# Cross-attention blocks followed by top-8 routed, capacity-limited expert feed-forward

A Trainium2 kernel in raw Bass, and a series of changes to it. Each change is traced through the code, then its result is given.

Each engine runs its own software-pipelined loop over the attention blocks, in which PE fills PSUM, ACT and DVE drain it, and Pool scatters routing entries into the `lists` tensor in DRAM. A second phase walks `nq` expert steps: Pool gathers token rows into `xg`, PE transposes them with `t_rows`, and the takes copy them to `xgt`. PE then runs the gate/up and down products with a block count chosen from `filled`, and Pool adds the results to the output rows by indirect DMA. Ordering is by hand-counted semaphores, such as `gt_full` and `gt_free` around the transposes, `gathered` for the gathers, `pool_order` for chained Pool work and `lists_out` for the scatters.

## The inputs

The reference program's inputs, by name, type and shape:

~~~text
x: float32 [16, 256, 1024]
ctx_512: float32 [16, 256, 256]
g_xattn: float32 [1]
g_ffn: float32 [1]
L0_ffn_w_cls: float32 [64, 1024]
L0_ffn_bias: float32 [64]
L0_ffn_w_gate_up: float32 [32, 1024, 1024]
L0_ffn_w_down: float32 [32, 512, 1024]
~~~

## The kernel

This version passes the check below. Parts that the changes do not touch are left out, as marked.

~~~python
from contextlib import ExitStack
import concourse.bass as bass
from concourse import mybir
F32 = mybir.dt.float32
F16 = mybir.dt.float16
I32 = mybir.dt.int32
U32 = mybir.dt.uint32
ALU = mybir.AluOpType
ACT = mybir.ActivationFunctionType
AXX = mybir.AxisListType.X
P = 128
D = 32
G = 4
KV = 8
NH = G * KV
S = 256
T2 = S // P
H = NH * D
KB = H // P
NROUTED = 32
NALL = 64
TOPK = 8
CAP = 512
CT = CAP // P
FF = 512
FB = FF // P
ROUTE_SCALE = 1.5
LN_EPS = 1e-5
ROUTE_EPS = 1e-20
XS_SCALE = 64.0
C_SCALE = 16.0
W_SCALE = 256.0
A_SCALE = 32.0
M_SCALE = 32768.0
VW = 2 * D
NO_SLOT = float(1 << 20)
FILLS = ["M1", "Q0", "L", "Q1", "M0", "Q2", "C", "Q3"]
Q_SLOT = {3: 0, 4: 1, 6: 2}
CHUNKS = FB + 2
HALF = 1024
BLOCK_ORDER = (1, 2, 3, 0)
Y_BANK = (4, 0, 2, 4)
FREE = 2
Y_FREE = 8
LATE_BATCHES = 4
class Tally:
    def __init__(self, engine, sem, base=0):
        self.engine, self.sem, self.base, self.n = engine, sem, base, 0
    def add(self, instruction):
        instruction.then_inc(self.sem, 1)
        self.n += 1
        return self.base + self.n
    def wait(self, value=None):
        self.engine.wait_ge(self.sem, self.base + self.n if value is None else value)
    def close(self, steps):
        assert self.n == steps, (self.n, steps)
def gated_block_kernel(nc, x, ctx_512, g_xattn, g_ffn, w_cls, bias, w_gate_up, w_down, out, nb=16, ne=NROUTED):
# ... lines 58 to 66 left out
    pairs = nc.dram_tensor("pairs", [ntok, 2 * H], F16).ap()
    lists = nc.dram_tensor("lists", [(NROUTED + 1) * CAP, 2], I32).ap()
# ... lines 69 to 71 left out
    with ExitStack() as whole:
        stack = [whole]
        def sb(name, shape, dt=F32):
            return stack[-1].enter_context(nc.sbuf_tensor(name, shape, dt))
        def sem(name):
            return whole.enter_context(nc.semaphore(name))
        psum = whole.enter_context(nc.psum_tensor("psum", [P, 8, 512], F32))
# ... lines 79 to 181 left out
        X_BANK = (5, 7)
# ... lines 183 to 195 left out
        lists_set = sem("lists_set")
        lists_out = [sem("lists_out0"), sem("lists_out1")]
        w_in = [sem(f"w_in{i}") for i in range(CHUNKS)]
        slots_in = [sem("slots_in0"), sem("slots_in1")]
        gslots_in = [sem("gslots_in0"), sem("gslots_in1")]
        gathered = sem("gathered")
        first_in = [sem(f"first_in{c}") for c in range(CT)]
        filled_set = sem("filled_set")
        xg_clear = sem("xg_clear")
        added = sem("added")
        consts = sem("consts")
        dve_order = sem("dve_order")
        pool_order = sem("pool_order")
        setup_dve = sem("setup_dve")
        setup_act = sem("setup_act")
        wc_t = sem("wc_t")
        var_ready = sem("var_ready")
        rstd_ready = sem("rstd_ready")
        nmr_ready = sem("nmr_ready")
# ... lines 215 to 243 left out
        def on(b, lag):
            return not isinstance(b, int) or 0 <= b + lag < nb
        def at_step(b, n):
            return isinstance(b, int) and b == n
# ... lines 248 to 254 left out
        def of_p(b, name):
            return nth_fill(b - 1, name)
        def of_q(b, name):
            return nth_fill(b - 2, name)
# ... lines 259 to 266 left out
        def x_bank(name, b):
            n = nth_fill(b, name) if isinstance(b, int) else nth_fill(2, name)
            return n % 2
        def before(name, b):
            if isinstance(b, int):
                return (nth_fill(b, name) - 1) // 2
            return (nth_fill(2, name) - 1) // 2 + len(FILLS) // 2 * (b - 2)
        def step_p(b, name):
            return b if name == "M1" else b - 1
        def step_r(b, name):
            return b + 2
# ... lines 278 to 281 left out
        def loops(eng, step, hinted=None, lead=3):
            for b in range(-2, lead):
                step(b, b % 2)
            trips = (nb - 3 - lead) // 2
            with (nc.Fori(0, trips, engines=[hinted], hint_back_edge=True) if hinted else eng.Fori(0, trips)) as i:
                step(2 * i + lead, 1)
                step(2 * i + lead + 1, 0)
            for b in range(nb - 3, nb + 3):
                step(b, b % 2)
        def early(b):
            return isinstance(b, int) and b >= nb
# ... lines 293 to 296 left out
        def is_first(b):
            return isinstance(b, int) and b == 0
        def loops2(eng, step):
            step(0, 0, False)
            step(1, 1, False)
            trips = (nq - 4) // 2
            with eng.Fori(0, trips) as i:
                step(2 * i + 2, 0, False)
                step(2 * i + 3, 1, False)
            for e in range(2 * trips + 2, nq):
                step(e, e % 2, e == nq - 1)
# ... lines 308 to 463 left out
            def step2(e, par, last):
                if is_first(e):
                    for i in range(CHUNKS):
                        weights(1, i)
                    for half_out in lists_out:
                        sp.wait_ge(half_out, 8 * T2 * TOPK * (nb - 2))
                    sp.wait_ge(first_out, 2 * 16 * T2)
                    get_gslots(1, 1)
                    sp.dma_start(slots[:, 1], lists_v[1]).then_inc(slots_in[1], 16)
                    for half_out in lists_out:
                        sp.wait_ge(half_out, 8 * T2 * TOPK * nb)
                    get_gslots(2, 0)
                    return
                if not last:
                    for i in (0, 1, 2):
                        weights(e + 1, i)
                if not isinstance(e, int) or e + 2 < nq:
                    get_gslots(e + 2, par)
                if not last:
                    for i in (3, FB, FB + 1):
                        weights(e + 1, i)
# ... lines 485 to 487 left out
        def _(pool):
# ... lines 489 to 527 left out
            def low_q(b, k):
                taken, n = q_taken(b, f"Q{k}")
                pool.wait_ge(taken, n)
                pool.tensor_tensor(ql[:, k // 2, 2 * (k % 2):2 * (k % 2) + 2], qf[:, k % 2],
                                   qh[:, k // 2, 2 * (k % 2):2 * (k % 2) + 2], ALU.subtract).then_inc(qlo_ready, 1)
            def max_pairs(b, hf):
                pool.wait_ge(s_free, 32 * b + 16 * (hf + 1))
# ... lines 535 to 537 left out
                chain(pool.tensor_copy(mpair[:, hf, :, 0, :], mneg[:]))
                pool.tensor_tensor(mpair[:, hf, :, 1, :], mneg[:], mpair[:, hf, :, 0, :], ALU.subtract).then_inc(mpair_ready, 1)
            def factors(b):
                pool.wait_ge(mask_ready, b + 1)
# ... lines 542 to 570 left out
            def entries(b, par):
                if b > 1:
                    pool.wait_ge(lists_out[par], 8 * T2 * TOPK * (b - par))
                pool.tensor_scalar(dest[:, par], picked[:, 0], NO_SLOT, None, ALU.add).then_inc(pool_order, 1)
                pool.tensor_copy(entry[:, par, :, 1].bitcast(F32), picked[:, 1]).then_inc(pool_order, 1)
                pool_n[0] += 2
                chain(pool.tensor_copy(entry[:, par, :, 0], token[:].rearrange("p t k -> p (t k)")))
                pool.tensor_scalar(token[:], token[:], float(S), None, ALU.add).then_inc(entry_ready, 1)
            def scatter(b, par, first, last, after=None):
                if b == 0 and first == 0:
                    pool.wait_ge(lists_set, 16)
                pool.wait_ge(entry_ready, b + 1)
                if after is not None:
                    pool.wait_ge(v_full, after)
                for n in range(first, last):
                    pool.indirect_dma_start(
                        out=lists, out_offset=bass.IndirectOffsetOnAxis(ap=dest[:, par, n:n + 1].bitcast(U32), axis=0),
                        in_=entry[:, par, n, :], in_offset=None, bounds_check=(NROUTED + 1) * CAP - 1,
                        oob_is_err=False).then_inc(lists_out[par], 16)
            def scatter_first(b):
                pool.wait_ge(first_ready, b - nb + 3)
                for t in range(T2):
                    pool.indirect_dma_start(
                        out=lists, out_offset=bass.IndirectOffsetOnAxis(ap=dest0[:, b % 2, t:t + 1].bitcast(U32), axis=0),
                        in_=entry0[:, b % 2, t, :], in_offset=None, bounds_check=(NROUTED + 1) * CAP - 1,
                        oob_is_err=False).then_inc(first_out, 16)
            def gather_first():
                pool.wait_ge(gslots_in[0], 16)
                pool.wait_ge(pairs_out, 16 * cut)
                pool.wait_ge(xg_clear, 1)
                chain(pool.tensor_tensor(spare[:, 2:3], spare[:, 3:4], spare[:, 3:4], ALU.mult))
                gather_rows(0, 0)
            def gather_rows(e, par):
                rows = cut * S if is_first(e) else ntok
                for c in range(CT):
                    pool.indirect_dma_start(
                        out=xg[:, c].rearrange("p a h -> p (a h)"), out_offset=None, in_=pairs[0:rows],
                        in_offset=bass.IndirectOffsetOnAxis(ap=gslots[:, par, c, 0:1].bitcast(U32), axis=0),
                        bounds_check=rows - 1, oob_is_err=False).then_inc(first_in[c] if is_first(e) else gathered, 16)
            SHARE = (0, 0, 3, 3, 2, 3, 1, 2)
            LATE = (0, 0, 3, 3, 3, 3, 4, 0)
            def step(b, par):
                for kv in range(KV):
                    if kv == 0 and on(b, -3) and not early(b):
                        picks(b - 3, 0)
                    if kv == 0 and on(b, 2):
                        norm1(b + 2)
                    if kv == 0 and on(b, 0):
                        max_pairs(b, 1)
                    if kv == 0 and on(b, -3) and not early(b):
                        picks(b - 3, 1)
                    if kv == 1 and at_step(b, nb - 1):
                        gather_first()
                    elif kv == 1 and on(b, -4) and not early(b):
                        scatter(b - 4, par, 14, 16, 8 * b + kv - 2)
                    if kv == 1 and on(b, -3) and not early(b):
                        entries(b - 3, 1 - par)
                    if kv == (3 if early(b) or at_step(b, nb - 1) else 4) and on(b, -1):
                        norm2(b - 1)
                    if kv == 5 and on(b, 1):
                        max_pairs(b + 1, 0)
                    if kv in Q_SLOT and on(b, 2):
                        low_q(b + 2, Q_SLOT[kv])
                    if kv == 6 and on(b, -2) and on_pool(b - 2):
                        factors(b - 2)
                    if at_step(b, nb):
                        if kv in (2, 3):
                            scatter(b - 3, 1 - par, 9 * (kv - 2), 9 if kv == 2 else T2 * TOPK)
                    elif at_step(b, nb + 1):
                        if kv == 3:
                            scatter_first(b - 3)
                            scatter(b - 3, 1 - par, 0, 12)
                    elif early(b):
                        if kv == 3:
                            scatter_first(b - 3)
                    elif kv >= 2 and on(b, -3):
                        share = LATE if at_step(b, nb - 1) or at_step(b, nb - 2) else SHARE
                        first = sum(share[:kv])
                        scatter(b - 3, 1 - par, first, first + share[kv], 8 * b + kv - 2)
                    if kv == 7 and on(b, 2):
                        low_q(b + 2, 3)
# ... lines 652 to 654 left out
            def carry_wait(n):
                pool.wait_ge(pool_order, n0 + n)
                pool.tensor_tensor(spare[:, 2:3], spare[:, 3:4], spare[:, 3:4], ALU.mult).then_inc(pool_order, 1)
            pool.wait_ge(pairs_out, 16 * nb)
            pool.wait_ge(x2_out, 16 * nb)
            def gather(e, par):
                pool.wait_ge(gslots_in[par], 8 * e + 16 if par == 0 else 8 * (e + 1))
                pool.wait_ge(gt_full, 8 * e)
                carry_wait(0 if isinstance(e, int) and e == 1 else (CT + 1) * (e - 2) + 1)
                gather_rows(e, par)
            def add(e, par, last):
                pool.wait_ge(slots_in[par], 8 * e + 16 if par == 0 else 8 * (e + 1))
                if not is_first(e):
                    pool.wait_ge(added, 16 * CT * e)
                for i, c in enumerate(BLOCK_ORDER):
                    pool.wait_ge(y_free, 8 * e + 2 * (i + 1) + Y_FREE)
                    carry_wait((CT + 1) * e + i + 2 - (max(0, e + 3 - nq) if isinstance(e, int) else 0))
                    pool.indirect_dma_start(
                        out=o_rows, out_offset=bass.IndirectOffsetOnAxis(ap=slots[:, par, c, 0:1].bitcast(U32), axis=0),
                        in_=ys[:, par, c, :], in_offset=None, bounds_check=ntok - 1, oob_is_err=False,
                        compute_op=ALU.add).then_inc(added, 16)
            def step2(e, par, last):
                if not isinstance(e, int) or e + 2 < nq:
                    gather(e + 2, par)
                add(e, par, last)
            scatter(nb - 2, nb % 2, 12, T2 * TOPK)
            gather(1, 1)
            scatter(nb - 1, 1 - nb % 2, 0, T2 * TOPK)
            for half_out in lists_out:
                pool.wait_ge(half_out, 8 * T2 * TOPK * nb)
            loops2(pool, step2)
            pool.wait_ge(added, 16 * CT * nq)
        @block.scalar
        def _(act):
# ... lines 689 to 846 left out
            TAKES = ((0, 0), (0, 1), (1, 1), (2, 1))
# ... lines 848 to 858 left out
            def step2(e, par, last):
                if is_first(e):
                    silu(0, 2)
                    act_hi(0, 2)
                    dn_hi(0, 1)
                else:
                    silu(e, 0)
                    gu_hi(e, 3, 0)
                    act_hi(e, 0)
                    gu_hi(e, 3, 1)
                    for j in (1, 2):
                        silu(e, j)
                        dn_hi(e, j - 1)
                        act_hi(e, j)
                silu(e, 3)
                act_hi(e, 3)
                act.wait_ge(slots_in[par], 8 * e + 16 if par == 0 else 8 * (e + 1))
                if is_first(e):
                    act.wait_ge(x2_out, 16 * nb)
                    act.wait_ge(pairs_out, 16 * nb)
                for i in range(CT):
                    for n2 in range(2):
                        if is_first(e) and (i, n2) == (CT - 1, 1):
                            for u in range(4, 8):
                                take_second(u)
                        y_out(e, par, i, n2)
                        if is_first(e) and (i, n2) in TAKES:
                            take_second(TAKES.index((i, n2)))
                        if i == 0 and not last:
                            gu_hi(e + 1, 0, n2)
                    if i < 2 and not last:
                        gu_hi(e + 1, 1, i)
                if not last:
                    if not is_first(e):
                        get_slots(e + 1, 1 - par)
                    gu_hi(e + 1, 2, 0)
                    gu_hi(e + 1, 2, 1)
            loops2(act, step2)
        @block.vector
        def _(dve):
            setup = Tally(dve, dve_order)
            def link(ins, tally):
                tally.add(ins)
                tally.wait()
# ... lines 903 to 911 left out
            def router_rows():
                for u in range(2):
                    dve.wait_ge(wc_t, u + 1)
                    dve.tensor_copy(wc[:, :, u, :], ps_w16[:, 0:KB * NALL].rearrange("p (k e) -> p k e", k=KB)).then_inc(setup_dve, 1)
                dve.wait_ge(setup_dve, 5)
            def carry_wait(tally):
                tally.add(dve.memset(spare[:, 0:1], 0.0))
# ... lines 919 to 968 left out
            def low_x(b, t):
                dve.wait_ge(xhi_ready, 4 * b + 2 * t + 2)
                dve.tensor_tensor(xs[:, t, 1], xn[:, t], xs[:, t, 0], ALU.subtract).then_inc(xs_ready, 1)
            def bc(ap, shape):
                return ap.to_broadcast(shape)
            def router_a(b, tally):
# ... lines 975 to 979 left out
                link(dve.tensor_reduce(lmax[:], lg[:], AXX, ALU.max), tally)
                dve.tensor_scalar(lneg[:], lmax[:], -1.0 / (XS_SCALE * W_SCALE), None, ALU.mult).then_inc(lneg_ready, 1)
            def router_b(b, tally):
                dve.wait_ge(lexp_ready, 2 * b + 2)
# ... lines 984 to 990 left out
                for t in range(T2):
                    tally.add(dve.max(top[:, t], biased[:, t]))
                tally.wait()
            def router_i(b, tally):
                if not is_first(b):
                    dve.wait_ge(entry_ready, b)
                tally.wait()
                carry_wait(tally)
                for t in range(T2):
                    tally.add(dve.max_index(topi[:, t], top[:, t], biased[:, t]))
                    tally.add(dve.match_replace(left[:, t], top[:, t], biased[:, t], -1e30))
                tally.wait()
                dve.tensor_tensor(mask[:], left[:], biased[:], ALU.not_equal).then_inc(mask_ready, 1)
                tally.add(dve.tensor_copy(topf[:], topi[:]))
            def router_w(b, tally):
                dve.wait_ge(mask_ready, b + 1)
                tally.wait()
                link(dve.tensor_tensor(wsel[:], score[:], mask[:], ALU.mult), tally)
                tally.add(dve.tensor_reduce(wsum[:, :, 0], wsel[:], AXX, ALU.add))
                tally.add(dve.tensor_reduce(wzero[:, :, 0], wsel[:, :, NROUTED:], AXX, ALU.add))
                tally.wait()
                link(dve.tensor_scalar(wsum[:], wsum[:], ROUTE_EPS, None, ALU.add), tally)
                link(dve.reciprocal(wrec[:], wsum[:]), tally)
# ... lines 1014 to 1018 left out
            def positions(b, tally):
# ... lines 1020 to 1022 left out
                link(dve.tensor_tensor(pos[:], px[:, 0:2], bc(carry[:].unsqueeze(1), [P, T2, NROUTED]), ALU.add), tally)
                dve.tensor_tensor(carry[:], px[:, 2], carry[:], ALU.add).then_inc(x_free[x], 1)
                tally.wait()
                link(dve.tensor_tensor(place[:], pos[:], bc(slot0[:].unsqueeze(1), [P, T2, NROUTED]), ALU.add), tally)
                link(dve.scalar_tensor_tensor(out=place[:], in0=pos[:], scalar=float(CAP), in1=place[:],
                                              op0=ALU.is_lt, op1=ALU.mult), tally)
                dve.tensor_tensor(hot[:].rearrange("p t k e -> p (t k) e"),
                                  bc(iota_e[:].unsqueeze(1), [P, T2 * TOPK, NROUTED]),
                                  bc(topf[:].rearrange("p t k -> p (t k)").unsqueeze(2), [P, T2 * TOPK, NROUTED]),
                                  ALU.is_equal).then_inc(list_ready, 1)
                if isinstance(b, int) and b == cut - 1:
                    dve.wait_ge(x_free[x], before("C", step_r(b, "C")) + 1)
                    tally.add(dve.tensor_scalar(slot0[:, 0:1], carry[:, 0:1], -1.0, float(CAP) - NO_SLOT, ALU.mult, ALU.add))
                    tally.add(dve.tensor_scalar(before_cut[:], carry[0:1, 0:1], float(CAP), None, ALU.min))
                    dve.tensor_copy(filled[:, 0:1], carry[0:1, 0:1]).then_inc(filled_set, 1)
                    tally.wait()
            def first_entries(b, tally):
                dve.wait_ge(list_ready, b + 1)
                tally.wait()
                link(dve.tensor_tensor(spot0[:, b % 2], place[:, :, 0], mask[:, :, 0], ALU.mult), tally)
                tally.add(dve.tensor_scalar(dest0[:, b % 2], spot0[:, b % 2], NO_SLOT, None, ALU.add))
                tally.add(dve.tensor_copy(entry0[:, b % 2, :, 1].bitcast(F32), coef[:, :, 0]))
                link(dve.tensor_copy(entry0[:, b % 2, :, 0], token[:, :, 0]), tally)
                dve.memset(place[:, :, 0:1], 0.0).then_inc(first_ready, 1)
            def entries_a(b, tally):
# ... lines 1048 to 1050 left out
                if not on_pool(b - 1):
                    tally.wait()
                else:
                    dve.wait_ge(entry_ready, b)
# ... lines 1055 to 1057 left out
            def entries_b(b, par, tally):
                tally.wait()
                link(dve.tensor_reduce(picked[:], pick[:].rearrange("p w t k e -> p w (t k) e"), AXX, ALU.add), tally)
                if not (isinstance(b, int) and b < 2):
# ... lines 1062 to 1064 left out
                link(dve.tensor_copy(entry[:, par, :, 0], token[:].rearrange("p t k -> p (t k)")), tally)
                dve.tensor_scalar(token[:], token[:], float(S), None, ALU.add).then_inc(entry_ready, 1)
                dve.wait_ge(entry_ready, b + 1)
            N_A, N_OUT, N_R1, N_R2, N_W, N_R3 = 7, 1, 7, 26, 9, 8
            def own(b):
                return (N_A * on(b, 2) + N_OUT * (3 * on(b, -1) + 5 * on(b, 0))
                        + N_R1 * on(b, -1) + (N_R2 - N_W * on_pool(b - 2)) * on(b, -2) + N_R3 * (on(b, -3) and early(b))
                        + 4 * (on(b, -2) and apart(b - 2)) + 2 * at_step(b, cut + 1))
            def orders(b):
                if isinstance(b, int):
                    return sum(own(i) for i in range(-2, b))
                return orders(3) + own(3) * (b - 3)
            def gu_lo(e, j, h):
                dve.wait_ge(wgu_hi, 2 * FB * e + 2 * j + h + 1)
                dve.scalar_tensor_tensor(out=wgu[:, j, h, 1], in0=wraw[:, j, h * HALF:(h + 1) * HALF], scalar=W_SCALE,
                                         in1=wgu[:, j, h, 0], op0=ALU.mult, op1=ALU.subtract).then_inc(wgu_lo, 1)
            def dn_lo(e, n2):
                dve.wait_ge(wdn_hi, 2 * e + n2 + 1)
                dve.scalar_tensor_tensor(out=wdn[:, n2, 1], in0=wraw[:, FB + n2], scalar=W_SCALE, in1=wdn[:, n2, 0],
                                         op0=ALU.mult, op1=ALU.subtract).then_inc(wdn_lo, 1)
            def take_t(e, u):
                c, part = u // 2, u % 2
                dve.wait_ge(gt_full, 8 * e + u + 1)
                dve.tensor_copy(xgt[:, part, :, c * P:(c + 1) * P],
                                (ps_early16 if is_first(e) else ps_g16)[u % 2].rearrange("p (k t) -> p k t", k=KB)).then_inc(gt_free, 1)
            def gate_up(e, j):
                n = FB * e + j
                dve.wait_ge(gu_full, 2 * n + 2)
                dve.wait_ge(sg_ready, n + 1)
                if not (isinstance(n, int) and n < 2):
                    dve.wait_ge(alo_ready, n - 1)
                dve.scalar_tensor_tensor(out=a32[:, j % 2], in0=ps_gu[:, j % 2, 1],
                                         scalar=A_SCALE / (XS_SCALE * W_SCALE), in1=sg[:, j % 2],
                                         op0=ALU.mult, op1=ALU.mult).then_inc(a32_ready, 1)
            def act_lo(e, j):
                n = FB * e + j
                dve.wait_ge(ahi_ready, n + 1)
                dve.tensor_tensor(apair[:, 1, j], a32[:, j % 2], apair[:, 0, j], ALU.subtract).then_inc(alo_ready, 1)
            def step(b, par):
                tally = Tally(dve, dve_order, orders(b))
# ... lines 1105 to 1109 left out
                for kv in range(KV):
# ... lines 1111 to 1167 left out
                        stats_x(b - 1, 1, tally)
                    if kv == 4 and on(b, -1):
                        norm_shift(1, nth_norm2(b - 1))
                    if kv == 5 and on(b, -2):
                        router_i(b - 2, tally)
                    if kv == 5 and at_step(b, nb):
                        gu_lo(0, 1, 0)
                    if kv == 6 and on(b, -1) or kv == 7 and on(b, -1) and not at_step(b, nb):
                        low_x(b - 1, kv - 6)
                    if 3 <= kv < 7 and at_step(b, nb - 1):
                        take_t(0, 2 * (kv - 3))
                        take_t(0, 2 * (kv - 3) + 1)
                    if kv == 2 and at_step(b, nb + 1):
                        gu_lo(0, 2, 1)
                        gate_up(0, 1)
                        act_lo(0, 1)
                    if kv == 6 and at_step(b, nb + 1):
                        gu_lo(0, 3, 0)
                        gu_lo(0, 3, 1)
                tally.close(own(b))
            loops(dve, step, mybir.EngineType.DVE)
            dve.wait_ge(x_free[x_bank("C", nb + 1)], before("C", nb + 1) + 1)
            dve.tensor_copy(filled[:, 2:], carry[0:1, 1:]).then_inc(filled_set, 1)
            dve.tensor_scalar(filled[:, 1:2], carry[0:1, 0:1], float(CAP), before_cut[:], ALU.min, ALU.subtract).then_inc(filled_set, 1)
            def step2(e, par, last):
                if is_first(e):
                    dn_lo(0, 0)
                    dn_lo(0, 1)
                else:
                    gate_up(e, 0)
                    gu_lo(e, 3, 0)
                    act_lo(e, 0)
                    gu_lo(e, 3, 1)
                    for j in (1, 2):
                        gate_up(e, j)
                        act_lo(e, j)
                        dn_lo(e, j - 1)
                gate_up(e, 3)
                act_lo(e, 3)
                if is_first(e):
                    for h in range(6):
                        gu_lo(1, h // 2, h % 2)
                    return
                if not last:
                    take_t(e + 1, 0)
                    take_t(e + 1, 1)
                    gu_lo(e + 1, 0, 0)
                    take_t(e + 1, 2)
                    gu_lo(e + 1, 0, 1)
                    take_t(e + 1, 3)
                    gu_lo(e + 1, 1, 0)
                    take_t(e + 1, 4)
                    take_t(e + 1, 5)
                    gu_lo(e + 1, 1, 1)
                    take_t(e + 1, 6)
                    take_t(e + 1, 7)
                    gu_lo(e + 1, 2, 0)
                    gu_lo(e + 1, 2, 1)
            loops2(dve, step2)
        @block.tensor
        def _(pe):
            pe.wait_ge(consts, 2)
            def router_rows():
                pe.wait_ge(setup_act, 2)
                pe.wait_ge(setup_dve, 3)
                for u in range(2):
                    if u:
                        pe.wait_ge(setup_dve, 4)
                    for k in range(KB):
                        mm = pe.transpose(ps_w16[:, k * NALL:(k + 1) * NALL], wcpair[:, u, k * P:(k + 1) * P], ident[0:NALL, 0:NALL])
                    mm.then_inc(wc_t, 1)
            def take_bank(name, b):
                n = before(name, b)
# ... lines 1241 to 1243 left out
            def q_transpose(b, k):
# ... lines 1245 to 1248 left out
                for i in range(2):
                    for t in range(T2):
                        mm = pe.transpose(px[:, (2 * i + t) * P:(2 * i + t + 1) * P],
                                          xq[:, t, (2 * k + i) * P:(2 * k + i + 1) * P], identf[:])
                mm.then_inc(x_full, 1)
            def m_transpose(b, hf):
                pe.wait_ge(mpair_ready, 2 * b + hf + 1)
                px = take_bank(f"M{hf}", step_p(b, f"M{hf}"))
                for t in range(T2):
                    mm = pe.transpose(px[0:32, t * P:(t + 1) * P], mpair[:, hf, t].rearrange("p a h -> p (a h)"), ident[:])
                mm.then_inc(x_full, 1)
            def scores(b, par, kv, t):
                if kv % 4 == 0 and t == 0:
# ... lines 1262 to 1264 left out
                for pr in range(2):
# ... lines 1266 to 1268 left out
                    for i in range(2):
                        h = head(kv, 2 * pr + i)
                        mm = pe.matmul(ps_s[:, pr, i * S:(i + 1) * S], qs[0:96, par, h, t * P:(t + 1) * P],
                                       ks[0:96, par, kv, :], start=True, stop=True)
                    mm.then_inc(s_full, 1)
            def scores_t(b, par, kv, tt):
                if kv % 4 == 0 and tt == 0:
                    pe.wait_ge(mrow_in[kv // 4], 32 * (b + 1))
                for pr in range(2):
# ... lines 1278 to 1281 left out
                    pe.matmul(ps_t[:, pr], ks[0:98, par, kv, tt * P:(tt + 1) * P], qs[0:98, par, h:h + 5:4, :],
                              start=True, stop=True).then_inc(t_full, 1)
            def values(b, par, kv, u):
                if u == 0:
# ... lines 1286 to 1308 left out
            def logits(b):
                take_bank("L", b + 2)
                px = ps_x[x_bank("L", b + 2)]
                for t in range(T2):
                    pe.wait_ge(xt_in[t], 16 * (b + 1))
                    for part in range(2):
                        for k in range(KB):
                            mm = pe.matmul(px[:, t * 2 * NALL:(t + 1) * 2 * NALL], xt[:, t, part, k, :],
                                           wc[:, k].rearrange("p a e -> p (a e)"), start=(part == 0 and k == 0),
                                           stop=(part == 1 and k == KB - 1))
                mm.then_inc(x_full, 1)
            def counts(b):
                pe.wait_ge(mask_ready, b + 1)
                take_bank("C", b + 2)
                px = ps_x[x_bank("C", b + 2)]
                m0, m1 = mask[:, 0, 0:NROUTED], mask[:, 1, 0:NROUTED]
                n = NROUTED
                pe.matmul(px[:, 0:n], tri[:], m0, start=True, stop=True)
                pe.matmul(px[:, n:2 * n], ones[:], m0, start=True, stop=False)
                pe.matmul(px[:, n:2 * n], tri[:], m1, start=False, stop=True)
                pe.matmul(px[:, 2 * n:3 * n], ones[:], m0, start=True, stop=False)
                pe.matmul(px[:, 2 * n:3 * n], ones[:], m1, start=False, stop=True).then_inc(x_full, 1)
            def t_rows(e, u, skipped=0):
                c, part = u // 2, u % 2
                if is_first(e):
                    if u == 0:
                        pe.wait_ge(s_free, 32 * nb)
                    pe.wait_ge(first_in[c], 16)
                elif u == 0:
                    pe.wait_ge(gathered, 16 * CT * e)
                pe.wait_ge(gt_free, 8 * e + u - 1 + FREE)
                for k in range(KB):
                    mm = pe.transpose((ps_early16 if is_first(e) else ps_g16)[u % 2][:, k * P:(k + 1) * P], xg[:, c, part, k * P:(k + 1) * P], ident[:])
                mm.then_inc(gt_full, 1 + 2 * skipped)
            def step(b, par):
                def scored(kv, t):
                    if kv == 0 and on(b, 0):
                        scores(b, par, KV - 1, t)
                    if kv > 0 and on(b, 1):
                        scores(b + 1, 1 - par, kv - 1, t)
                def valued(kv, u):
                    if kv < 2 and on(b, -1):
                        values(b - 1, 1 - par, kv + KV - 2, u)
                    if kv >= 2 and on(b, 0):
                        values(b, par, kv - 2, u)
                for kv in range(KV):
                    if on(b, 0):
                        scores_t(b, par, kv, 0)
                    scored(kv, 0)
                    if kv in (4, 6) and on(b, 2):
                        q_transpose(b + 2, Q_SLOT[kv])
                    valued(kv, 0)
                    if on(b, 0):
                        scores_t(b, par, kv, 1)
                    scored(kv, 1)
                    if kv == 3 and on(b, 2):
                        q_transpose(b + 2, 0)
                    if kv < 3 and on(b, -1):
                        o_transpose(b - 1, kv + KV - 3)
                    if kv >= 3 and on(b, 0):
                        o_transpose(b, kv - 3)
                    valued(kv, 1)
                    if kv == 2 and on(b, 0):
                        m_transpose(b, 1)
                    if kv == (1 if at_step(b, nb) else 3) and on(b, -2) and not at_step(b, nb + 1):
                        logits(b - 2)
                    if kv == 5 and on(b, 1):
                        m_transpose(b + 1, 0)
                    if kv == 6 and on(b, -2) and not early(b):
                        counts(b - 2)
                    if kv == 7 and on(b, 2):
                        q_transpose(b + 2, 3)
                    if kv == 7 and at_step(b, -2):
                        router_rows()
                    if kv == 7 and at_step(b, -1):
                        pe.wait_ge(setup_dve, 5)
                    if 3 <= kv < 7 and at_step(b, nb - 1):
                        t_rows(0, 2 * (kv - 3))
                        t_rows(0, 2 * (kv - 3) + 1)
            TERMS = ((0, 0), (0, 1), (1, 0))
            def up_half(n, s, w, nt, h):
                pe.wait_ge(wgu_lo, 2 * n + h + 1)
                for k in range(KB):
                    for a, c in TERMS:
                        mm = pe.matmul(ps_gu[:, s, h, 0:nt * P], w[:, a, k, :], xgt[:, c, k, 0:nt * P],
                                       start=(k == 0 and (a, c) == (0, 0)), stop=(k == KB - 1 and a == 1))
                mm.then_inc(gu_full, 1)
            def up(e, n, s, j, nt):
                pe.wait_ge(gt_free, 8 * e + 2 * nt + FREE)
                pe.wait_ge(a32_ready, n - 1 + FREE)
                pe.wait_ge(y_free, 8 * e - 4 + 2 * s + Y_FREE)
                for h in range(2):
                    up_half(n, s, wgu[:, bass.ds(j, 1), h].rearrange("p j a (k f) -> p (j a) k f", k=KB), nt, h)
            def up_first(j, nt):
                pe.wait_ge(gt_free, 2 * nt + FREE)
                pe.wait_ge(a32_ready, j - 1 + FREE)
                for h in range(2):
                    up_half(j, j % 2, wgu[:, j, h].rearrange("p a (k f) -> p a k f", k=KB), nt, h)
                    if (j, h) == (1, 0):
                        counts(nb - 2)
                    if (j, h) == (1, 1):
                        logits(nb - 1)
                    if (j, h) == (2, 1):
                        counts(nb - 1)
            def down_part(c, n2, k):
                i = BLOCK_ORDER.index(c)
                w = wdn[:, n2].rearrange("p a (k h) -> p a k h", k=FB)
                for a, o in ((0, 0), (1, 0), (0, 1)):
                    mm = pe.matmul(psum[:, Y_BANK[i] + n2, :], apair[:, o, k, c * P:(c + 1) * P], w[:, a, k, :],
                                   start=(k == 0 and (a, o) == (0, 0)), stop=(k == FB - 1 and o == 1))
                return mm
            def down(e, c, skipped):
# ... lines 1421 to 1423 left out
                if i > 0:
                    pe.wait_ge(a32_ready, FB * e + FB - 2 + i + FREE)
                for ks in (range(FB - 1), range(FB - 1, FB)):
                    for n2 in range(2):
# ... lines 1428 to 1433 left out
                        if FB - 1 in ks:
                            mm.then_inc(y_full, 1 + 2 * skipped * n2)
            def products(e, nt):
                if is_first(e):
                    for j in range(FB):
                        up_first(j, nt)
                    pe.wait_ge(x_free[0], before("C", nb + 1) + 1 if x_bank("C", nb + 1) == 0 else before("L", nb + 1) + 1)
                    pe.wait_ge(x_free[1], before("C", nb + 1) + 1 if x_bank("C", nb + 1) == 1 else before("L", nb + 1) + 1)
                    pe.wait_ge(o_free, 8 * nb)
                else:
                    with pe.Fori(0, FB // 2) as jj:
                        for s in range(2):
                            up(e, FB * e + 2 * jj + s, s, 2 * jj + s, nt)
                for c in range(1, nt):
                    down(e, c, CT - nt if c == nt - 1 else 0)
                if nt == 1:
                    pe.wait_ge(y_free, 8 * e + Y_FREE)
                    pe.matmul(psum[:, Y_BANK[0] + 1, 0:1], ident[:], ident[:, 0:1], start=True, stop=True).then_inc(y_full, 2 * (CT - 1))
            def closing(e, last):
                pe.wait_ge(wdn_lo, 2 * e + 2)
                if not last:
                    for u in (0, 1):
                        t_rows(e + 1, u)
                pe.wait_ge(y_free, 8 * e + 1 + Y_FREE)
                for k in range(FB):
                    pe.wait_ge(alo_ready, FB * e + k + 1)
                    mm = down_part(0, 0, k)
                    if not last and k < 2:
                        t_rows(e + 1, 2 + k)
                mm.then_inc(y_full, 1)
            def opening(e, nt):
                pe.wait_ge(y_free, 8 * ((nq if e is None else e) - 1) + 2 + Y_FREE)
                for k in range(FB):
                    mm = down_part(0, 1, k)
                    if k == 0 and e is not None and nt <= 2:
                        mm.then_inc(gt_full, 4)
                    if k + 4 < 2 * nt:
                        t_rows(e, k + 4, CT - nt if k + 5 == 2 * nt else 0)
                mm.then_inc(y_full, 1)
            def body(e, nt):
                if not is_first(e):
                    opening(e, nt)
                products(e, nt)
            def step2(e, last):
                n = pe.value_load(filled[0:1, bass.ds(e, 1)], min_val=0, max_val=ntok)
                with pe.If(n < 2 * P + 1):
                    with pe.If(n < P + 1):
                        body(e, 1)
                    with pe.Else():
                        body(e, 2)
                with pe.Else():
                    with pe.If(n < 3 * P + 1):
                        body(e, 3)
                    with pe.Else():
                        body(e, 4)
                closing(e, last)
            loops(pe, step, mybir.EngineType.PE)
            pe.wait_ge(t_free, 32 * nb)
            pe.wait_ge(filled_set, 1)
            step2(0, False)
            pe.wait_ge(filled_set, 3)
            with nc.Fori(1, nq - 1, engines=[mybir.EngineType.PE], hint_back_edge=True) as e:
                step2(e, False)
            step2(nq - 1, True)
            opening(None, 0)
_INS = ['x', 'ctx_512', 'g_xattn', 'g_ffn', 'L0_ffn_w_cls', 'L0_ffn_bias', 'L0_ffn_w_gate_up', 'L0_ffn_w_down']
_OUTS = [((16, 256, 1024), 'float32')]
def kernel(**inputs):
    import numpy as _np
    import concourse.bacc as _bacc
    from concourse import mybir as _mybir
    from concourse.bass_utils import run_bass_kernel_spmd as _run
    nc = _bacc.Bacc("TRN2", target_bir_lowering=False, num_devices=1)
    arrays, args = {}, []
    for name in _INS:
        a = _np.ascontiguousarray(inputs[name])
        arrays[f"in_{name}_dram"] = a
        args.append(nc.dram_tensor(f"in_{name}_dram", a.shape, _mybir.dt.from_np(a.dtype), kind="ExternalInput").ap())
    for i, (shape, dtype) in enumerate(_OUTS):
        dt = _mybir.dt.from_np(_np.dtype(dtype))
        args.append(nc.dram_tensor(f"out_{i}_dram", shape, dt, kind="ExternalOutput").ap())
# ... lines 1515 to 1518 left out
~~~

## The check

Each version is built for the chip and then run in the instruction-level simulator with its race detector on. The run must end, and the outputs must be finite and agree with the reference within bounds. A version can fail by a data race (a PSUM bank conflict among them), a semaphore race, a deadlock, NaN or inf, wrong values, a read of memory that it has not written, or a refusal by the build. The simulator fills memory that was never written with NaN and refuses most reads of bytes that still belong to an earlier tile.

## Change 1, to the kernel above

This one passes the check and is taken as given; a later change starts from it.

~~~diff
--- before.py
+++ after.py
@@ -22,6 +22,7 @@
 TOPK = 8
 CAP = 512
 CT = CAP // P
+UP_COLUMNS = {1: P, 2: 7 * P // 4, 3: 3 * P, 4: CAP}
 FF = 512
 FB = FF // P
 ROUTE_SCALE = 1.5
@@ -202,6 +203,7 @@
         first_in = [sem(f"first_in{c}") for c in range(CT)]
         filled_set = sem("filled_set")
         xg_clear = sem("xg_clear")
+        none_set = sem("none_set")
         added = sem("added")
         consts = sem("consts")
         dve_order = sem("dve_order")
@@ -662,6 +664,11 @@
                 pool.wait_ge(gt_full, 8 * e)
                 carry_wait(0 if isinstance(e, int) and e == 1 else (CT + 1) * (e - 2) + 1)
                 gather_rows(e, par)
+            def gather_none():
+                pool.wait_ge(gt_full, 8 * nq)
+                pool.iota(gslots[:, nq % 2], pattern=[[0, CT], [0, 2]], base=int(NO_SLOT), channel_multiplier=0).then_inc(none_set, 1)
+                pool.wait_ge(none_set, 1)
+                gather_rows(nq, nq % 2)
             def add(e, par, last):
                 pool.wait_ge(slots_in[par], 8 * e + 16 if par == 0 else 8 * (e + 1))
                 if not is_first(e):
@@ -676,6 +683,8 @@
             def step2(e, par, last):
                 if not isinstance(e, int) or e + 2 < nq:
                     gather(e + 2, par)
+                if last:
+                    gather_none()
                 add(e, par, last)
             scatter(nb - 2, nb % 2, 12, T2 * TOPK)
             gather(1, 1)
@@ -1223,6 +1232,8 @@
                     take_t(e + 1, 7)
                     gu_lo(e + 1, 2, 0)
                     gu_lo(e + 1, 2, 1)
+                else:
+                    dve.memset(spare[:, 1:2], 0.0).then_inc(gt_free, FREE)
             loops2(dve, step2)
         @block.tensor
         def _(pe):
@@ -1382,15 +1393,15 @@
                         router_rows()
                     if kv == 7 and at_step(b, -1):
                         pe.wait_ge(setup_dve, 5)
-                    if 3 <= kv < 7 and at_step(b, nb - 1):
-                        t_rows(0, 2 * (kv - 3))
-                        t_rows(0, 2 * (kv - 3) + 1)
+                    if kv >= 4 and at_step(b, nb - 1):
+                        t_rows(0, 2 * (kv - 4))
+                        t_rows(0, 2 * (kv - 4) + 1)
             TERMS = ((0, 0), (0, 1), (1, 0))
             def up_half(n, s, w, nt, h):
                 pe.wait_ge(wgu_lo, 2 * n + h + 1)
                 for k in range(KB):
                     for a, c in TERMS:
-                        mm = pe.matmul(ps_gu[:, s, h, 0:nt * P], w[:, a, k, :], xgt[:, c, k, 0:nt * P],
+                        mm = pe.matmul(ps_gu[:, s, h, 0:UP_COLUMNS[nt]], w[:, a, k, :], xgt[:, c, k, 0:UP_COLUMNS[nt]],
                                        start=(k == 0 and (a, c) == (0, 0)), stop=(k == KB - 1 and a == 1))
                 mm.then_inc(gu_full, 1)
             def up(e, n, s, j, nt):
@@ -1449,16 +1460,15 @@
                 if nt == 1:
                     pe.wait_ge(y_free, 8 * e + Y_FREE)
                     pe.matmul(psum[:, Y_BANK[0] + 1, 0:1], ident[:], ident[:, 0:1], start=True, stop=True).then_inc(y_full, 2 * (CT - 1))
-            def closing(e, last):
+            def closing(e):
                 pe.wait_ge(wdn_lo, 2 * e + 2)
-                if not last:
-                    for u in (0, 1):
-                        t_rows(e + 1, u)
+                for u in (0, 1):
+                    t_rows(e + 1, u)
                 pe.wait_ge(y_free, 8 * e + 1 + Y_FREE)
                 for k in range(FB):
                     pe.wait_ge(alo_ready, FB * e + k + 1)
                     mm = down_part(0, 0, k)
-                    if not last and k < 2:
+                    if k < 2:
                         t_rows(e + 1, 2 + k)
                 mm.then_inc(y_full, 1)
             def opening(e, nt):
@@ -1474,27 +1484,26 @@
                 if not is_first(e):
                     opening(e, nt)
                 products(e, nt)
-            def step2(e, last):
+            def step2(e):
                 n = pe.value_load(filled[0:1, bass.ds(e, 1)], min_val=0, max_val=ntok)
-                with pe.If(n < 2 * P + 1):
-                    with pe.If(n < P + 1):
+                with pe.If(n > UP_COLUMNS[2]):
+                    with pe.If(n > UP_COLUMNS[3]):
+                        body(e, 4)
+                    with pe.Else():
+                        body(e, 3)
+                with pe.Else():
+                    with pe.If(n > UP_COLUMNS[1]):
+                        body(e, 2)
+                    with pe.Else():
                         body(e, 1)
-                    with pe.Else():
-                        body(e, 2)
-                with pe.Else():
-                    with pe.If(n < 3 * P + 1):
-                        body(e, 3)
-                    with pe.Else():
-                        body(e, 4)
-                closing(e, last)
+                closing(e)
             loops(pe, step, mybir.EngineType.PE)
             pe.wait_ge(t_free, 32 * nb)
-            pe.wait_ge(filled_set, 1)
-            step2(0, False)
-            pe.wait_ge(filled_set, 3)
-            with nc.Fori(1, nq - 1, engines=[mybir.EngineType.PE], hint_back_edge=True) as e:
-                step2(e, False)
-            step2(nq - 1, True)
+            body(0, CT)
+            closing(0)
+            pe.wait_ge(filled_set, 2)
+            with nc.Fori(1, nq, engines=[mybir.EngineType.PE], hint_back_edge=True) as e:
+                step2(e)
             opening(None, 0)
 _INS = ['x', 'ctx_512', 'g_xattn', 'g_ffn', 'L0_ffn_w_cls', 'L0_ffn_bias', 'L0_ffn_w_gate_up', 'L0_ffn_w_down']
 _OUTS = [((16, 256, 1024), 'float32')]
~~~

## Change 2, to the kernel above

~~~diff
--- before.py
+++ after.py
@@ -587,6 +587,7 @@
                         out=lists, out_offset=bass.IndirectOffsetOnAxis(ap=dest[:, par, n:n + 1].bitcast(U32), axis=0),
                         in_=entry[:, par, n, :], in_offset=None, bounds_check=(NROUTED + 1) * CAP - 1,
                         oob_is_err=False).then_inc(lists_out[par], 16)
+                    chain(pool.tensor_tensor(spare[:, 2:3], spare[:, 3:4], spare[:, 3:4], ALU.mult))
             def scatter_first(b):
                 pool.wait_ge(first_ready, b - nb + 3)
                 for t in range(T2):
~~~

The change issues, after every indirect DMA in `scatter`, a small Pool multiply into `spare[:, 2:3]` through `chain`, which counts on `pool_order`. Two things are to be checked: whether the `pool_order` values awaited within each Pool step, looped steps included, count these added increments, and whether the `n0`-based thresholds of `carry_wait` still match `pool_order` after the two `scatter` calls that follow the block loop.

`chain` receives an instruction that is already issued, so its wait can only follow it; `max_pairs` relies on this when it reads `mpair` right after. `entries` keeps the count with `pool_n[0] += 2`. Within a step an added multiply therefore brings its own increment and wait. What breaks stands in straight-line code behind the block loop.

There `gather(1, 1)` calls `carry_wait(0)`: it waits for `n0`, writes `spare[:, 2:3]`, increments `pool_order`, and does not wait for that increment. Four gather DMAs come next. `scatter(nb - 1, ...)` waits for 16 on `entry_ready`, which block-loop work supplies, starts one DMA and issues the new multiply into the same `spare[:, 2:3]`. Nothing orders the two writes.

The skill's GPSIMD page says that consecutive Pool instructions are not a barrier. Each core would write the same product to its own partitions in turn, so a chip loses nothing here, but the check counts a data race. A second fault is met later: `gather(2, ...)` waits for `n0` + 1, which the scatter's sixteen chained increments pass by themselves.

Verdict: it fails with a data race.

Result: the version failed with a data race.

~~~text
RaceCondition: Single-core race (core 0)
WRITE(spare) without proper synchronization with prior op WRITE(spare) which is Pool instruction #1043, but this WRITE is only synchronized with Pool instructions through #1042.
Prior Instruction I-3831 :  PL TensorTensor wait:S[pool_order]>=642 out=[dt.float32@spare_set+2:[[5, 128], [1, 1]]] in=[dt.float32@spare_set+3:[[5, 128], [1, 1]], dt.float32@spare_set+3:[[5, 128], [1, 1]]] op=AluOpType.mult  update:S[pool_order]++1
Current Instruction I-3848 :  PL TensorTensor out=[dt.float32@spare_set+2:[[5, 128], [1, 1]]] in=[dt.float32@spare_set+3:[[5, 128], [1, 1]], dt.float32@spare_set+3:[[5, 128], [1, 1]]] op=AluOpType.mult  update:S[pool_order]++1
~~~

## Change 3, on top of change 1

~~~diff
--- before.py
+++ after.py
@@ -1042,9 +1042,7 @@
                 if isinstance(b, int) and b == cut - 1:
                     dve.wait_ge(x_free[x], before("C", step_r(b, "C")) + 1)
                     tally.add(dve.tensor_scalar(slot0[:, 0:1], carry[:, 0:1], -1.0, float(CAP) - NO_SLOT, ALU.mult, ALU.add))
-                    tally.add(dve.tensor_scalar(before_cut[:], carry[0:1, 0:1], float(CAP), None, ALU.min))
-                    dve.tensor_copy(filled[:, 0:1], carry[0:1, 0:1]).then_inc(filled_set, 1)
-                    tally.wait()
+                    link(dve.tensor_scalar(before_cut[:], carry[0:1, 0:1], float(CAP), None, ALU.min), tally)
             def first_entries(b, tally):
                 dve.wait_ge(list_ready, b + 1)
                 tally.wait()
@@ -1183,9 +1181,9 @@
                         gu_lo(0, 1, 0)
                     if kv == 6 and on(b, -1) or kv == 7 and on(b, -1) and not at_step(b, nb):
                         low_x(b - 1, kv - 6)
-                    if 3 <= kv < 7 and at_step(b, nb - 1):
-                        take_t(0, 2 * (kv - 3))
-                        take_t(0, 2 * (kv - 3) + 1)
+                    if kv >= 4 and at_step(b, nb - 1):
+                        take_t(0, 2 * (kv - 4))
+                        take_t(0, 2 * (kv - 4) + 1)
                     if kv == 2 and at_step(b, nb + 1):
                         gu_lo(0, 2, 1)
                         gate_up(0, 1)
~~~

The change drops the write of `filled[:, 0:1]` with its `filled_set` increment, and moves DVE's `take_t(0, ...)` calls in step `nb - 1` from `kv` 3–6 to 4–7. Two things are to be checked: whether PE's wait for 2 on `filled_set` covers every `filled` entry still read, and whether `take_t` and PE's `t_rows` in that step can always advance through `gt_full` and `gt_free`.

With the `filled[:, 0:1]` copy gone, `filled_set` has two increments, both behind DVE's `loops`: `filled[:, 2:]` and `filled[:, 1:2]`. PE's wait for 2 needs both. `body(0, CT)` reads no count, and `value_load` runs for e from 1 to `nq - 1`, so columns 1 and up are all it reads. The edited branch still makes two additions to `tally`, one by `tally.add` and one by `link`, as `2 * at_step(b, cut + 1)` expects, and `link` ends in the wait that orders `before_cut`.

`take_t(0, u)` waits for `gt_full` u + 1, given by `t_rows(0, u)`. `t_rows(0, u)` waits for `gt_free` u - 1 + `FREE`, that is u - 1 takes over the base. Both sides now handle pair i at `kv` 4 + i. PE's pair i needs at most 2i takes, all from lower pairs; DVE's pair i needs PE's pair i alone. `counts(b - 2)` at `kv` 6 needs `router_i(b - 2)` at `kv` 5, which DVE issues ahead of pair 1's takes. The order PE 0, DVE 0, PE 1, DVE 1 and onward never turns back.

Verdict: it passes the check.

Result: the version passed the check.

## Change 4, on top of change 3

~~~diff
--- before.py
+++ after.py
@@ -1391,15 +1391,15 @@
                         router_rows()
                     if kv == 7 and at_step(b, -1):
                         pe.wait_ge(setup_dve, 5)
-                    if kv >= 4 and at_step(b, nb - 1):
-                        t_rows(0, 2 * (kv - 4))
-                        t_rows(0, 2 * (kv - 4) + 1)
+                    if 3 <= kv < 7 and at_step(b, nb - 1):
+                        t_rows(0, 2 * (kv - 3))
+                        t_rows(0, 2 * (kv - 3) + 1)
             TERMS = ((0, 0), (0, 1), (1, 0))
             def up_half(n, s, w, nt, h):
                 pe.wait_ge(wgu_lo, 2 * n + h + 1)
                 for k in range(KB):
                     for a, c in TERMS:
-                        mm = pe.matmul(ps_gu[:, s, h, 0:UP_COLUMNS[nt]], w[:, a, k, :], xgt[:, c, k, 0:UP_COLUMNS[nt]],
+                        mm = pe.matmul(ps_gu[:, s, h, 0:nt * P], w[:, a, k, :], xgt[:, c, k, 0:nt * P],
                                        start=(k == 0 and (a, c) == (0, 0)), stop=(k == KB - 1 and a == 1))
                 mm.then_inc(gu_full, 1)
             def up(e, n, s, j, nt):
~~~

The change moves PE's `t_rows(0, ...)` calls back to `kv` 3–6 and restores `nt * P` columns in the gate/up matmuls, leaving `UP_COLUMNS` to choose the body. Two things are to be checked: whether `t_rows` can get its `gt_free` counts from DVE's `take_t` at `kv` 4–7 without a cycle of waits, and whether all `nt * P` columns of `xgt` are validly written in each body.

`t_rows(0, u)` asks u - 1 takes over the base `FREE`, so the pair at PE's `kv` 3 needs none. DVE's `take_t(0, 0)` and `take_t(0, 1)` at `kv` 4 wait for `gt_full` 1 and 2, which that pair gave. PE's `kv` 4 pair needs two takes, from DVE's `kv` 4. At the end, u = 7 at PE's `kv` 6 needs six takes, done by DVE's `kv` 6, and those need `gt_full` 6, given at PE's `kv` 5. `counts(b - 2)` at `kv` 6 needs `router_i` at DVE's `kv` 5, behind only the first two takes. Each of these waits points to earlier work, so they close no cycle.

`take_t(e, u)` writes part `u % 2` of block `u // 2`, columns `c * P:(c + 1) * P`. `up` waits for 8e + 2 * `nt` + `FREE`: the first 2 * `nt` takes, which fill both parts of columns `0:nt * P`. `closing` transposes u = 0 to 3; `opening` adds 4 and 5 for three blocks, or 4 to 7 for four. `up_first` waits for all eight takes. The thresholds 128, 224 and 384 keep n within `nt * P` for one to three blocks, and four blocks hold all `CAP` slots.

Verdict: it passes the check.

Result: the version passed the check.
